# Gpsimd down-projection dequantisation: persistent staging buffers and earlier scheduling of half the chunks

A Trainium2 kernel in raw Bass, reviewed for correctness before it was run.

## The reference

~~~python
import numpy as np
import jax
import jax.numpy as jnp
def _softmax(x, axis=-1):
    return jax.nn.softmax(x, axis=axis)
def _gelu(x):
    return jax.nn.gelu(x, approximate=True)
def _silu(x):
    return jax.nn.silu(x)
def _sigmoid(x):
    return jax.nn.sigmoid(x)
def _layernorm(x, axis=-1, eps=1e-05):
    m = jnp.mean(x, axis=axis, keepdims=True)
    v = jnp.var(x, axis=axis, keepdims=True)
    return (x - m) / jnp.sqrt(v + eps)
def _scatter_add(tgt, idx, src, axis=0):
    return tgt.at[idx].add(src)
def _segment_sum(src, seg, n):
    return jax.ops.segment_sum(src, seg, n)
kernel_name = 'mk_prb_d2_jaxref_r8_eaea96'
def setup_inputs(seed: int=0):
    np.random.seed(seed)
    _w = jnp.asarray
    def _L0_attn_setup():
        import jax, jax.numpy as jnp
        import numpy as np
        N_HEADS = 32
        N_KV_HEADS = 8
        DIM = 512
        HEAD_DIM = DIM // N_HEADS
        N_REP = N_HEADS // N_KV_HEADS
        ROPE_THETA = 10000.0
        def _apply_rope(x):
            seq = x.shape[2]
            hd = x.shape[-1]
            inv_freq = 1.0 / ROPE_THETA ** (jnp.arange(0, hd, 2, dtype=jnp.float32) / hd)
            angles = jnp.arange(seq, dtype=jnp.float32)[:, None] * inv_freq[None, :]
            cos = jnp.cos(angles)[None, None]
            sin = jnp.sin(angles)[None, None]
            x1 = x[..., 0::2]
            x2 = x[..., 1::2]
            r1 = x1 * cos - x2 * sin
            r2 = x1 * sin + x2 * cos
            return jnp.stack([r1, r2], axis=-1).reshape(x.shape)
        key = jax.random.key(seed)
        k1, k2, k3 = jax.random.split(key, 3)
        bs, seq = (1, 256)
        x = jax.random.normal(k1, (bs, seq, DIM), dtype=jnp.float32)
        w_qkv = jax.random.normal(k2, (DIM, HEAD_DIM * (N_HEADS + 2 * N_KV_HEADS)), dtype=jnp.float32) * 0.02
        w_o = jax.random.normal(k3, (N_HEADS * HEAD_DIM, DIM), dtype=jnp.float32) * 0.02
        return {'x': x, 'w_qkv': w_qkv, 'w_o': w_o}
    _L0_attn_in = _L0_attn_setup()
    def _L0_ffn_setup():
        import jax, jax.numpy as jnp
        import numpy as np
        NUM_EXPERTS = 4
        HIDDEN = 512
        RANK = 8
        ALPHA = 8.0
        SCALE = ALPHA / RANK
        key = jax.random.key(seed)
        ks = jax.random.split(key, 6)
        B, T, H, E, R = (4, 512, HIDDEN, NUM_EXPERTS, RANK)
        x = jax.random.normal(ks[0], (B, T, H), dtype=jnp.float32)
        W_up = jax.random.normal(ks[1], (H, H), dtype=jnp.float32) / np.sqrt(H)
        gate_w = jax.random.normal(ks[2], (E, H), dtype=jnp.float32) / np.sqrt(H)
        expert_bias = jnp.zeros((E,), dtype=jnp.float32)
        lora_A = jax.random.normal(ks[3], (E, R, H), dtype=jnp.float32) / np.sqrt(H)
        lora_B = jax.random.normal(ks[4], (E, H, R), dtype=jnp.float32) * 0.01
        return {'x': x, 'W_up': W_up, 'gate_w': gate_w, 'expert_bias': expert_bias, 'lora_A': lora_A, 'lora_B': lora_B}
    _L0_ffn_in = _L0_ffn_setup()
    def _L1_attn_setup():
        import jax, jax.numpy as jnp
        import numpy as np
        H = 32
        HKV = 8
        D = 512
        HD = D // H
        S = 128
        MASK_OUT = 0.9
        MIN_REMAIN = 128
        THETA = 10000.0
        def rope_tables(seq_len, hd):
            inv_freq = 1.0 / THETA ** (jnp.arange(0, hd, 2, dtype=jnp.float32) / hd)
            t = jnp.arange(seq_len, dtype=jnp.float32)
            freqs = jnp.outer(t, inv_freq)
            emb = jnp.concatenate([freqs, freqs], axis=-1)
            return (jnp.cos(emb), jnp.sin(emb))
        def rotate_half(x):
            x1, x2 = jnp.split(x, 2, axis=-1)
            return jnp.concatenate([-x2, x1], axis=-1)
        def apply_rope(x, cos, sin):
            return x * cos + rotate_half(x) * sin
        key = jax.random.key(seed)
        k0, k1, k2, k3, k4 = jax.random.split(key, 5)
        hidden_states = jax.random.normal(k0, (1, S, D), jnp.float32)
        Wq = jax.random.normal(k1, (D, D), jnp.float32) * 0.02
        Wk = jax.random.normal(k2, (HKV * HD, D), jnp.float32) * 0.02
        Wv = jax.random.normal(k3, (HKV * HD, D), jnp.float32) * 0.02
        Wo = jax.random.normal(k4, (D, D), jnp.float32) * 0.02
        return {'hidden_states': hidden_states, 'Wq': Wq, 'Wk': Wk, 'Wv': Wv, 'Wo': Wo}
    _L1_attn_in = _L1_attn_setup()
    def _L1_ffn_setup():
        import jax, jax.numpy as jnp
        import numpy as np
        BLOCK = 64
        NF4_CODE = jnp.array([-1.0, -0.6961928009986877, -0.5250730514526367, -0.39491748809814453, -0.28444138169288635, -0.18477343022823334, -0.09105003625154495, 0.0, 0.07958029955625534, 0.16093020141124725, 0.24611230194568634, 0.33791524171829224, 0.44070982933044434, 0.5626170039176941, 0.7229568362236023, 1.0], dtype=jnp.float32)
        def dequant_nf4(q, absmax, shape):
            w = NF4_CODE[q.reshape(-1)]
            w = w.reshape(-1, BLOCK) * absmax[:, None]
            return w.reshape(shape)
        key = jax.random.key(seed)
        ks = jax.random.split(key, 7)
        HD, M = (512, 1792)
        nblk = HD * M // BLOCK
        x = jax.random.normal(ks[0], (2, 256, HD), dtype=jnp.float32)
        gate_q = jax.random.randint(ks[1], (M, HD), 0, 16, dtype=jnp.int32)
        up_q = jax.random.randint(ks[2], (M, HD), 0, 16, dtype=jnp.int32)
        down_q = jax.random.randint(ks[3], (HD, M), 0, 16, dtype=jnp.int32)
        gate_absmax = jax.random.uniform(ks[4], (nblk,), dtype=jnp.float32) * 0.05
        up_absmax = jax.random.uniform(ks[5], (nblk,), dtype=jnp.float32) * 0.05
        down_absmax = jax.random.uniform(ks[6], (nblk,), dtype=jnp.float32) * 0.05
        return {'x': x, 'gate_q': gate_q, 'gate_absmax': gate_absmax, 'up_q': up_q, 'up_absmax': up_absmax, 'down_q': down_q, 'down_absmax': down_absmax}
    _L1_ffn_in = _L1_ffn_setup()
    _d = {'L0_attn_x': _L0_attn_in['x'], 'L0_attn_w_qkv': _L0_attn_in['w_qkv'], 'L0_attn_w_o': _L0_attn_in['w_o'], 'L0_ffn_W_up': _L0_ffn_in['W_up'], 'L0_ffn_gate_w': _L0_ffn_in['gate_w'], 'L0_ffn_expert_bias': _L0_ffn_in['expert_bias'], 'L0_ffn_lora_A': _L0_ffn_in['lora_A'], 'L0_ffn_lora_B': _L0_ffn_in['lora_B'], 'L1_attn_Wq': _L1_attn_in['Wq'], 'L1_attn_Wk': _L1_attn_in['Wk'], 'L1_attn_Wv': _L1_attn_in['Wv'], 'L1_attn_Wo': _L1_attn_in['Wo'], 'L1_ffn_gate_q': _L1_ffn_in['gate_q'], 'L1_ffn_gate_absmax': _L1_ffn_in['gate_absmax'], 'L1_ffn_up_q': _L1_ffn_in['up_q'], 'L1_ffn_up_absmax': _L1_ffn_in['up_absmax'], 'L1_ffn_down_q': _L1_ffn_in['down_q'], 'L1_ffn_down_absmax': _L1_ffn_in['down_absmax']}
    _x0 = _d['L0_attn_x']
    _d['L0_attn_x'] = jax.random.normal(jax.random.fold_in(jax.random.key(seed), 1), (2, 1024, 512), dtype=_x0.dtype)
    del _x0
    return _d
def reference(L0_attn_x, L0_attn_w_qkv, L0_attn_w_o, L0_ffn_W_up, L0_ffn_gate_w, L0_ffn_expert_bias, L0_ffn_lora_A, L0_ffn_lora_B, L1_attn_Wq, L1_attn_Wk, L1_attn_Wv, L1_attn_Wo, L1_ffn_gate_q, L1_ffn_gate_absmax, L1_ffn_up_q, L1_ffn_up_absmax, L1_ffn_down_q, L1_ffn_down_absmax):
    def _L0_attn_ref(x, w_qkv, w_o):
        import jax, jax.numpy as jnp
        import numpy as np
        N_HEADS = 32
        N_KV_HEADS = 8
        DIM = 512
        HEAD_DIM = DIM // N_HEADS
        N_REP = N_HEADS // N_KV_HEADS
        ROPE_THETA = 10000.0
        def _apply_rope(x):
            seq = x.shape[2]
            hd = x.shape[-1]
            inv_freq = 1.0 / ROPE_THETA ** (jnp.arange(0, hd, 2, dtype=jnp.float32) / hd)
            angles = jnp.arange(seq, dtype=jnp.float32)[:, None] * inv_freq[None, :]
            cos = jnp.cos(angles)[None, None]
            sin = jnp.sin(angles)[None, None]
            x1 = x[..., 0::2]
            x2 = x[..., 1::2]
            r1 = x1 * cos - x2 * sin
            r2 = x1 * sin + x2 * cos
            return jnp.stack([r1, r2], axis=-1).reshape(x.shape)
        bs, seq, _ = x.shape
        qkv = x @ w_qkv
        q_sz = N_HEADS * HEAD_DIM
        kv_sz = N_KV_HEADS * HEAD_DIM
        xq = qkv[..., :q_sz].reshape(bs, seq, N_HEADS, HEAD_DIM).transpose(0, 2, 1, 3)
        xk = qkv[..., q_sz:q_sz + kv_sz].reshape(bs, seq, N_KV_HEADS, HEAD_DIM).transpose(0, 2, 1, 3)
        xv = qkv[..., q_sz + kv_sz:].reshape(bs, seq, N_KV_HEADS, HEAD_DIM).transpose(0, 2, 1, 3)
        xq = _apply_rope(xq)
        xk = _apply_rope(xk)
        keys = jnp.repeat(xk, N_REP, axis=1)
        values = jnp.repeat(xv, N_REP, axis=1)
        scale = 1.0 / jnp.sqrt(jnp.float32(HEAD_DIM))
        scores = jnp.einsum('bhsd,bhtd->bhst', xq, keys) * scale
        causal = jnp.tril(jnp.ones((seq, seq), dtype=bool))[None, None]
        scores = jnp.where(causal, scores, -jnp.inf)
        probs = jax.nn.softmax(scores, axis=-1)
        out = jnp.einsum('bhst,bhtd->bhsd', probs, values)
        out = out.transpose(0, 2, 1, 3).reshape(bs, seq, N_HEADS * HEAD_DIM)
        return out @ w_o
    def _L0_ffn_ref(x, W_up, gate_w, expert_bias, lora_A, lora_B):
        import jax, jax.numpy as jnp
        import numpy as np
        NUM_EXPERTS = 4
        HIDDEN = 512
        RANK = 8
        ALPHA = 8.0
        SCALE = ALPHA / RANK
        B, T, H = x.shape
        E = gate_w.shape[0]
        x_flat = x.reshape(-1, H)
        logits = x_flat @ gate_w.T + expert_bias
        top1 = jnp.argmax(logits, axis=-1)
        one_hot = jax.nn.one_hot(top1, E, dtype=x_flat.dtype)
        base_out = jnp.einsum('bth,oh->bto', x, W_up)
        z = jnp.einsum('nh,erh->ner', x_flat, lora_A)
        d = jnp.einsum('ner,ehr->neh', z, lora_B) * SCALE
        delta = jnp.einsum('neh,ne->nh', d, one_hot)
        return base_out + delta.reshape(B, T, H)
    def _L1_attn_ref(hidden_states, Wq, Wk, Wv, Wo):
        import jax, jax.numpy as jnp
        import numpy as np
        H = 32
        HKV = 8
        D = 512
        HD = D // H
        S = 128
        MASK_OUT = 0.9
        MIN_REMAIN = 128
        THETA = 10000.0
        def rope_tables(seq_len, hd):
            inv_freq = 1.0 / THETA ** (jnp.arange(0, hd, 2, dtype=jnp.float32) / hd)
            t = jnp.arange(seq_len, dtype=jnp.float32)
            freqs = jnp.outer(t, inv_freq)
            emb = jnp.concatenate([freqs, freqs], axis=-1)
            return (jnp.cos(emb), jnp.sin(emb))
        def rotate_half(x):
            x1, x2 = jnp.split(x, 2, axis=-1)
            return jnp.concatenate([-x2, x1], axis=-1)
        def apply_rope(x, cos, sin):
            return x * cos + rotate_half(x) * sin
        B, Sq, Dm = hidden_states.shape
        dtype = hidden_states.dtype
        neg = jnp.finfo(dtype).min
        q = (hidden_states @ Wq.T).reshape(B, Sq, H, HD).transpose(0, 2, 1, 3)
        k = (hidden_states @ Wk.T).reshape(B, Sq, HKV, HD).transpose(0, 2, 1, 3)
        v = (hidden_states @ Wv.T).reshape(B, Sq, HKV, HD).transpose(0, 2, 1, 3)
        rep = H // HKV
        k = jnp.repeat(k, rep, axis=1)
        v = jnp.repeat(v, rep, axis=1)
        cos, sin = rope_tables(Sq, HD)
        qr = apply_rope(q, cos, sin)
        kr = apply_rope(k, cos, sin)
        draft = jnp.einsum('bhqd,bhkd->bhqk', qr, kr)
        qi = jnp.arange(Sq)
        ki = jnp.arange(Sq)
        causal_future = qi[:, None] < ki[None, :]
        draft = draft + jnp.where(causal_future, neg, jnp.asarray(0.0, dtype))
        num_remain = max(min(Sq, MIN_REMAIN), Sq - int(Sq * MASK_OUT))
        _, draft_indices = jax.lax.top_k(draft, num_remain)
        mask = jnp.full((B, H, Sq, Sq), neg, dtype)
        b_idx = jnp.arange(B)[:, None, None, None]
        h_idx = jnp.arange(H)[None, :, None, None]
        s_idx = jnp.arange(Sq)[None, None, :, None]
        mask = mask.at[b_idx, h_idx, s_idx, draft_indices].set(0.0)
        mask = jnp.where(causal_future[None, None, :, :], neg, mask)
        scores = jnp.einsum('bhqd,bhkd->bhqk', qr, kr) / np.sqrt(HD).astype(np.float32) + mask
        attn = jax.nn.softmax(scores, axis=-1)
        out = jnp.einsum('bhqk,bhkd->bhqd', attn, v)
        out = out.transpose(0, 2, 1, 3).reshape(B, Sq, Dm)
        return out @ Wo.T
    def _L1_ffn_ref(x, gate_q, gate_absmax, up_q, up_absmax, down_q, down_absmax):
        import jax, jax.numpy as jnp
        import numpy as np
        BLOCK = 64
        NF4_CODE = jnp.array([-1.0, -0.6961928009986877, -0.5250730514526367, -0.39491748809814453, -0.28444138169288635, -0.18477343022823334, -0.09105003625154495, 0.0, 0.07958029955625534, 0.16093020141124725, 0.24611230194568634, 0.33791524171829224, 0.44070982933044434, 0.5626170039176941, 0.7229568362236023, 1.0], dtype=jnp.float32)
        def dequant_nf4(q, absmax, shape):
            w = NF4_CODE[q.reshape(-1)]
            w = w.reshape(-1, BLOCK) * absmax[:, None]
            return w.reshape(shape)
        HD = x.shape[-1]
        M = gate_q.shape[0]
        Wg = dequant_nf4(gate_q, gate_absmax, (M, HD))
        Wu = dequant_nf4(up_q, up_absmax, (M, HD))
        Wd = dequant_nf4(down_q, down_absmax, (HD, M))
        g = jnp.einsum('bsh,mh->bsm', x, Wg)
        u = jnp.einsum('bsh,mh->bsm', x, Wu)
        h = jax.nn.silu(g) * u
        return jnp.einsum('bsm,hm->bsh', h, Wd)
    x = L0_attn_x
    xn = _layernorm(x, axis=-1)
    x = x + _L0_attn_ref(xn, L0_attn_w_qkv, L0_attn_w_o) + _L0_ffn_ref(xn, L0_ffn_W_up, L0_ffn_gate_w, L0_ffn_expert_bias, L0_ffn_lora_A, L0_ffn_lora_B)
    xn = _layernorm(x, axis=-1)
    x = x + _L1_attn_ref(xn, L1_attn_Wq, L1_attn_Wk, L1_attn_Wv, L1_attn_Wo) + _L1_ffn_ref(xn, L1_ffn_gate_q, L1_ffn_gate_absmax, L1_ffn_up_q, L1_ffn_up_absmax, L1_ffn_down_q, L1_ffn_down_absmax)
    return x
_drawn_inputs = setup_inputs
def setup_inputs(seed=0):
    import zlib
    import numpy as np
    out = dict(_drawn_inputs(seed))
    spreads = {'L0_ffn_expert_bias': (0.0, 0.8)}
    factors = {'L0_attn_w_qkv': 4.79,
     'L0_attn_w_o': 4.596,
     'L0_ffn_gate_w': 3.43,
     'L0_ffn_lora_A': 2.962,
     'L0_ffn_lora_B': 2.942,
     'L1_attn_Wq': 4.896,
     'L1_attn_Wk': 4.914,
     'L1_attn_Wv': 3.362,
     'L1_attn_Wo': 3.416,
     'L1_ffn_gate_absmax': 4.48,
     'L1_ffn_up_absmax': 4.539,
     'L1_ffn_down_absmax': 4.529}
    for name, (base, spread) in spreads.items():
        noise = np.random.default_rng([zlib.crc32(name.encode()), seed]).standard_normal(out[name].shape)
        drawn = base * np.exp(spread * noise) if base else spread * noise
        out[name] = jnp.asarray(drawn.astype(out[name].dtype))
    for name, factor in factors.items():
        out[name] = (out[name] * factor).astype(out[name].dtype)
    return out
~~~

## The kernel before

This version passed the check below.

Parts that the change does not touch are left out, as marked.

~~~python
from contextlib import ExitStack
import concourse.bass as bass
from concourse import mybir
F32 = mybir.dt.float32
BF16 = mybir.dt.bfloat16
I32 = mybir.dt.int32
ALU = mybir.AluOpType
ACT = mybir.ActivationFunctionType
AX = mybir.AxisListType
P = 128
T = 2048
D = 512
KC = D // P
NT = T // P
SEQ = 1024
NB = SEQ // P
H, KV, HD = 32, 8, 16
HALF = HD // 2
QK = (H + KV) * HD
QKV = QK + KV * HD
RB = QK // P
NE, NR = 4, 8
M = 1792
MC = M // P
TOP = 128
WINDOW = 8
WAVES = 32
NEG = -1.0e30
TAKEN = -3.0e38
NTILE = 2 * NB
SCOL = [P * j * (j + 1) // 2 for j in range(NB + 1)]
TB = 4
TW = T // TB
DQ = M // 4
CREDIT = 64
ONE_DMA = 16
POOL_JOINS = 4
def kernel_program(nc, poly, x, wqkv0, wo0, wup, gate_lora, expert_bias, lora_b, wqkv1, wo1,
                   gate_q, gate_am, up_q, up_am, down_q, down_am,
                   rope_cos, rope_sin, ident, causal, quantile, kappa, out):
    qkT = [nc.dram_tensor(f"qkT_{l}", [3, 2, QK, SEQ], BF16, kind="Internal").ap() for l in (0, 1)]
    v_d = [nc.dram_tensor(f"v_rows_{l}", [2, SEQ, KV * HD], F32, kind="Internal").ap() for l in (0, 1)]
    o_d = [nc.dram_tensor(f"attended_{l}", [WAVES, SEQ, 2 * HD], F32, kind="Internal").ap() for l in (0, 1)]
    xT_d = nc.dram_tensor("xT_rows", [P, KC, T], F32, kind="Internal").ap()
    w_d = nc.dram_tensor("gate_up_weights", [2, KC, P, M], F32, kind="Internal").ap()
    wd_d = nc.dram_tensor("down_weights", [MC, P, D], F32, kind="Internal").ap()
    ctx = ExitStack()
    with ctx:
        sems = {}
        def sem(name):
            if name not in sems:
                sems[name] = ctx.enter_context(nc.semaphore(name))
            return sems[name]
        def sb(c, name, shape, dt=F32):
            return c.enter_context(nc.sbuf_tensor(name, shape, dt))
        resid = sb(ctx, "resid", [P, NT, D])
        identf = sb(ctx, "identf", [P, P])
        identb = sb(ctx, "identb", [P, P], BF16)
        fold = sb(ctx, "fold", [P, HD])
        causalf = sb(ctx, "causalf", [P, P])
        causalb = sb(ctx, "causalb", [P, P], BF16)
        banks = ctx.enter_context(nc.psum_tensor("banks", [P, 8, 512], F32))
        def stand_alone(eng):
            eng.wait_ge(sem("started"), 1)
# ... lines 65 to 67 left out
        def credit(eng, l, *names):
            for n in names:
                eng.sem_inc(sem(f"{n}_{l}"), CREDIT)
        def barrier(eng, n):
            own = "pool_phase_ended" if eng is nc.gpsimd else "phase_ended"
            eng.drain().then_inc(sem(own), 1)
            eng.wait_ge(sem("phase_ended"), 4 * n)
            if n >= POOL_JOINS:
                eng.wait_ge(sem("pool_phase_ended"), n - POOL_JOINS + 1)
        def token_tile(i):
            return resid[:, bass.ds(i, 1), :].rearrange("p a n -> p (a n)")
        def over_tiles(eng, body):
            for seq in range(2):
                with eng.Fori(0, NB // 2 - seq) as t:
                    for k in range(2):
                        body(t * 2 + (k + seq * NB), t * 2 + k, seq, k, False)
            for k in range(2):
                body(NT - 2 + k, NB - 2 + k, 1, k, k == 1)
        def over_waves(eng, wave):
            with eng.Fori(0, WAVES // 2 - 1) as t:
                for k in range(2):
                    wave(t * 2 + k, k, 2)
            wave(WAVES - 2, 0, 1)
            wave(WAVES - 1, 1, 0)
        def project_buffers(c, l):
            b = {}
# ... lines 94 to 125 left out
        QKV_PS = banks[:, 0:2, :].rearrange("p a n -> p (a n)")
        UP_PS = banks[:, 2, :]
        TX_PS = banks[:, 3, :].rearrange("p (c n) -> p c n", c=KC)
        TR_PS = banks[:, 4:6, :].rearrange("p a n -> p (a n)")[:, 0:QK].rearrange("p (c n) -> p c n", c=RB)
        GL_PS = banks[:, 6, 0:NE + NE * NR]
        ZT_PS = banks[0:NE * NR, 7, 0:P]
        N_WEIGHTS = [9, 3]
        N_STORES = [4, 5]
        def slot_stores(l, i, k):
            return (i - k) * 8 * N_STORES[l]
        def project_sync(eng, l, b, wqkv):
# ... lines 137 to 150 left out
            for dst, src in loads:
                eng.dma_start(dst, src).then_inc(s("weights_in"), 16)
            def body(i, pos, seq, k, last):
                eng.wait_ge(sem(f"parts_ready_{l}"), CREDIT + i + 1)
                stand_alone(eng)
                for part in range(3):
                    dst = qkT[l][part, seq].rearrange("(c p) t -> p c t", p=P)
                    eng.dma_start(dst[:, :, bass.ts(pos, P)], b["parts", k][:, part]).then_inc(s(f"stored{k}"), 16)
                if l == 1:
                    eng.wait_ge(sem(f"xT_ready_{l}"), CREDIT + i + 1)
                    stand_alone(eng)
                eng.wait_ge(sem(f"qkv_free_{l}"), CREDIT + i + 1)
                stand_alone(eng)
                eng.dma_start(v_d[l][seq][bass.ts(pos, P), :], b["v", k][:, :]).then_inc(s(f"stored{k}"), 16)
                if l == 1:
                    eng.dma_start(xT_d[:, :, bass.ts(i, P)], b["xT", k][:, :, :]).then_inc(s(f"stored{k}"), 16)
                elif not (isinstance(i, int)):
                    eng.wait_ge(sem("x_used_0"), CREDIT + i + 1)
                    stand_alone(eng)
                    eng.dma_start(b["xin", k][:, :], x[bass.ts(i + 2, P), :]).then_inc(s(f"x_in{k}"), 16)
            over_tiles(eng, body)
            for k in range(2):
                eng.wait_ge(sem(f"stored{k}_{l}"), ONE_DMA + slot_stores(l, NT + k, k))
        def project_tensor(pe, l, b):
# ... lines 175 to 181 left out
            transpose_x(0, 0)
            def body(i, pos, seq, k, last):
                pe.wait_ge(sem(f"xT_ready_{l}"), CREDIT + i + 1)
                pe.wait_ge(sem(f"qkv_free_{l}"), CREDIT + i)
# ... lines 186 to 213 left out
        def project_scalar(act, l, b):
# ... lines 215 to 224 left out
            copy_x(0, 0)
            def body(i, pos, seq, k, last):
                if not last:
                    head(i + 1, 1 - k)
# ... lines 229 to 239 left out
        def project_vector(v, l, b):
# ... lines 241 to 272 left out
            norm(0, 0)
            def body(i, pos, seq, k, last):
                if not last:
                    norm(i + 1, 1 - k)
# ... lines 277 to 294 left out
                if l == 0:
# ... lines 296 to 309 left out
                    dve.tensor_tensor(b["zm", k][:, :].rearrange("p (e r) -> p e r", e=NE),
                                      GL_PS[:, NE:].rearrange("p (e r) -> p e r", e=NE),
                                      b["oh"][:, :].rearrange("p (e a) -> p e a", a=1).to_broadcast([P, NE, NR]),
                                      ALU.mult).then_inc(sem("zm_ready_0"), 1)
                v.wait_ge(sem(f"part1_ready_{l}"), CREDIT + i + 1)
# ... lines 315 to 324 left out
            over_tiles(v, body)
        def dequantise(eng, e, q, am, res, sign, mag, acc):
            def op(*a):
                e.tensor_scalar(*a)
                eng.drain()
            def op2(*a):
                e.tensor_tensor(*a)
                eng.drain()
            op(mag, q, 1.0, -7.5, ALU.mult, ALU.add)
            op(sign, mag, 2.0, 1.0, ALU.mult, ALU.mult)
            op(sign, sign, 1.0, -1.0, ALU.min, ALU.max)
            op2(mag, mag, sign, ALU.mult)
            op(mag, mag, 1.0, -4.0, ALU.mult, ALU.add)
            for y, co in ((acc, poly[0]), (res, poly[1])):
                op(y, mag, co[0], co[1], ALU.mult, ALU.add)
                for c in co[2:]:
                    op2(y, y, mag, ALU.mult)
                    op(y, y, 1.0, c, ALU.mult, ALU.add)
            op2(acc, acc, sign, ALU.mult)
            op2(res, res, acc, ALU.add)
            op2(res, res, am, ALU.mult)
        def dequantise_gate_up(pool, b):
            nc.gpsimd.memset(b["token"][:, :], 0.0)
            pool.drain()
            for m, (q_d, am_d) in enumerate(((gate_q, gate_am), (up_q, up_am))):
                with pool.Fori(0, KC) as c:
                    for u in range(4):
                        k, n = u % 2, (c + m * KC) * 2 + u // 2
                        cols = slice(u * DQ, (u + 1) * DQ)
                        pool.dma_start(b["q", k][:, :], q_d[bass.ts(c, P), cols]).then_inc(sem(f"dq_moved{k}"), 16)
                        for h in range(2):
                            pool.dma_start(b["am", k][64 * h:64 * h + 64, :],
                                           am_d[bass.ds(c * 2 + h, 1), cols].to_broadcast([64, DQ])
                                           ).then_inc(sem(f"dq_moved{k}"), 16)
                        pool.wait_ge(sem(f"dq_moved{k}"), n * 64 + 48)
                        nc.gpsimd.tensor_tensor(b["token"][:, :], b["token"][:, :], b["token"][:, :], ALU.mult)
                        dequantise(pool, nc.gpsimd, b["q", k][:, :], b["am", k][:, :], b["res", k][:, :],
                                   b["sign"][:, :], b["mag"][:, :], b["acc"][:, :])
                        pool.dma_start(w_d[m][bass.ds(c, 1), :, cols].rearrange("a p n -> (a p) n"),
                                       b["res", k][:, :]).then_inc(sem(f"dq_moved{k}"), 16)
            for k in range(2):
                pool.wait_ge(sem(f"dq_moved{k}"), 64 * 4 * KC)
        def attend_buffers(c, l):
            b = {}
            for k in range(2):
                b["K", k] = sb(c, f"K{l}{k}", [P, SEQ], BF16)
                b["Q", k] = sb(c, f"Q{l}{k}", [P, 2, SEQ], BF16)
                b["V", k] = sb(c, f"V{l}{k}", [P, NB, 32])
                b["O", k] = sb(c, f"O{l}{k}", [P, NB, 2 * HD])
                b["OT", k] = sb(c, f"OT{l}{k}", [P, 4, P])
                b["sum", k] = sb(c, f"sum{l}{k}", [P, 2, NB])
                b["rsum", k] = sb(c, f"rsum{l}{k}", [P, 2, NB])
                b["PT", k] = sb(c, f"PT{l}{k}", [P, NB, P])
                b["nmax", k] = sb(c, f"nmax{l}{k}", [P, 2, NB])
                b["P", k] = sb(c, f"P{l}{k}", [P, SEQ])
            b["zeroV"] = sb(c, f"zeroV{l}", [P, 32])
            if l == 1:
                for k in range(2):
                    b["S", k] = sb(c, f"S{k}", [P, 2, SCOL[NB]])
                    for n in STATE:
                        b[n, k] = sb(c, f"{n}{k}", [P, 2, NB])
                    b["junk", k] = sb(c, f"junk{k}", [P, SEQ], BF16)
                for n in [f"{e}{n}" for e in "pv" for n in range(1, 9)] + ["theta", "half", "minus", "cols"]:
                    b[n] = sb(c, n, [P, 2, NB])
                for k in range(3):
                    b["Y", k] = sb(c, f"Y{k}", [P, SEQ])
                b["E"] = sb(c, "E", [P, SCOL[NB]])
                b["top8"] = sb(c, "top8", [P, 2, NB, 8])
                b["pick"] = sb(c, "pick", [P, 2, NB, 8])
                b["iota8"] = sb(c, "iota8", [P, 8])
                b["dw_q"] = sb(c, "dw_q", [P, D // 2], I32)
                for n in ("am", "res", "sign", "mag", "acc"):
                    b[f"dw_{n}"] = sb(c, f"dw_{n}", [P, D // 2])
                b["token"] = sb(c, "token", [P, 1])
                b["after"] = sb(c, "after", [P, 2, NB, 8])
                b["settled"] = sb(c, "settled", [P, 2, NB])
                b["open"] = sb(c, "open", [P, 32])
                b["openT"] = sb(c, "openT", [P, 32])
                b["row"] = sb(c, "row", [P, 1])
                b["any"] = sb(c, "any", [1, 1], I32)
                b["quant"] = sb(c, "quant", [P, NB])
                b["kappa"] = sb(c, "kappa", [P, NB])
            return b
        STATE = ("max", "ssq", "t", "nt", "cnt", "lo", "clo", "hi", "chi", "kap", "blo", "bhi")
        def width(j):
            return P * (j + 1)
        ACT_PASSES = 4 * 2 * (NB - 1) + NB - 1
        def s_ps(n):
            return banks[:, 2 * (n % 2):2 * (n % 2) + 2, :].rearrange("p a n -> p (a n)")
        def pt_ps(m):
            return banks[:, 4 + m % 2, :].rearrange("p (c q) -> p c q", c=4)
        OT_PS = banks[:, 6, :].rearrange("p (a q) -> p a q", a=4)
        OQ_PS = banks[:, 7, 0:4 * HD].rearrange("p (a d) -> p a d", a=4)
        HALVES = [1 if j < 4 else 2 for j in range(NB)]
        PT_AT = [sum((HALVES * 2)[:n]) for n in range(NTILE + 1)]
        PT_WAVE = PT_AT[NTILE]
        def attend_sync(eng, l, b):
            def s(n):
                return sem(f"{n}_{l}")
            credit_dma(eng, f"o_out0_{l}", f"o_out1_{l}")
            if l == 1:
                eng.dma_start(b["quant"][:, :], quantile).then_inc(sem("tables_in"), 16)
                eng.dma_start(b["kappa"][:, :], kappa).then_inc(sem("tables_in"), 16)
            with eng.Fori(0, 2) as q:
                with eng.Fori(0, KV) as g:
                    for k in range(2):
                        w = (q * KV + g) * 2 + k
                        eng.wait_ge(sem(f"s_done_{l}"), CREDIT + (w - 1) * NTILE)
                        stand_alone(eng)
                        for part in range(3):
                            rows = qkT[l][part][bass.ds(q, 1)].rearrange("a r t -> (a r) t")
                            kr = rows[bass.ds(g * HD + H * HD, HD), :]
                            qr = rows[bass.ds(g * 4 * HD + k * 2 * HD, 2 * HD), :].rearrange("(h d) t -> d h t", d=HD)
                            for rep in range(3 if part < 2 else 2):
                                at = (3 * part + rep) * HD
# ... lines 440 to 443 left out
                        stand_alone(eng)
                        vr = v_d[l][bass.ds(q, 1)].rearrange("a (c p) d -> (a p) c d", p=P)
                        eng.dma_start(b["V", k][:, :, 0:HD], vr[:, :, bass.ds(g * HD, HD)]).then_inc(s(f"v_in{k}"), 16)
            for k in range(2):
                eng.wait_ge(sem(f"o_out{k}_{l}"), ONE_DMA + 16 * WAVES // 2)
        def attend_tensor(pe, l, b):
            def scores(n, k, w):
# ... lines 451 to 528 left out
        def attend_scalar(act, l, b):
# ... lines 530 to 559 left out
            NJ = NB - 1
            PASS = 2 * NJ
            def square(n, k, w):
                r, j = divmod(n, NB)
                if j:
                    act.wait_ge(sem("s_stored_1"), CREDIT + w * NTILE + (n + 1))
                    one(k, w, 0, r, j, ACT.Square, j * P, "ssq", None)
            def one(k, w, p, r, j, func, cols, result, bias):
                n = p * PASS + r * NJ + j - 1
                act.wait_ge(sem("act_pass_1"), CREDIT + w * ACT_PASSES + (n - 1))
# ... lines 570 to 635 left out
        def bracket(eng, e, b, tmp, k, rs, signed):
            target = TOP - 3.5
            up, down, dlo, dclo, dhi, dchi, move, step = (b[f"{tmp}{n}"][:, rs, 1:NB] for n in range(1, 9))
            c = {n: b[n, k][:, rs, 1:NB] for n in STATE}
            ts, tt = e.tensor_scalar, e.tensor_tensor
            cnt = b["cnt", k][:, signed, 1:NB]
            tt(cnt, cnt, b["cols"][:, signed, 1:NB], ALU.add)
            eng.drain()
            tt(cnt, cnt, b["half"][:, signed, 1:NB], ALU.mult)
            eng.drain()
            ts(up, c["cnt"], TOP + 0.25, None, ALU.is_gt)
            ts(down, c["cnt"], TOP - WINDOW + 0.75, None, ALU.is_lt)
            ts(step, c["cnt"], 1.0, -target, ALU.mult, ALU.add)
            ends = ((dlo, c["t"], c["lo"], up), (dclo, c["cnt"], c["clo"], up),
                    (dhi, c["t"], c["hi"], down), (dchi, c["cnt"], c["chi"], down))
            for d, new, old, _ in ends:
                tt(d, new, old, ALU.subtract)
# ... lines 653 to 656 left out
            tt(c["blo"], c["blo"], up, ALU.add)
            tt(c["bhi"], c["bhi"], down, ALU.add)
            tt(move, up, down, ALU.add)
            eng.drain()
            for d, _, old, _ in ends:
# ... lines 662 to 667 left out
            tt(off, c["lo"], c["t"], ALU.subtract)
            ts(ahead, c["clo"], 1.0, -target, ALU.mult, ALU.add)
            eng.drain()
            ts(both, both, 1.0, 1.0, ALU.min, ALU.mult)
            tt(span, span, ahead, ALU.mult)
            ts(counts, counts, 1.0, 1.0, ALU.max, ALU.mult)
            tt(off, off, step, ALU.subtract)
            eng.drain()
            if eng is nc.gpsimd:
                tt(counts, counts, b["minus"][:, rs, 1:NB], ALU.pow)
            else:
                e.reciprocal(counts, counts)
            eng.drain()
            tt(span, span, counts, ALU.mult)
            eng.drain()
            tt(span, span, off, ALU.add)
            eng.drain()
            tt(span, span, both, ALU.mult)
            eng.drain()
            tt(step, step, span, ALU.add)
            eng.drain()
            tt(step, step, move, ALU.mult)
            eng.drain()
            tt(c["t"], c["t"], step, ALU.add)
            eng.drain()
            if eng is nc.gpsimd:
                ts(c["nt"], c["t"], -1.0, None, ALU.mult)
                eng.drain()
        def attend_gpsimd(pool, b):
            g = nc.gpsimd
            PASS = 2 * (NB - 1)
            credit(pool, 1, "t_ready", "t4_ready")
            g.memset(b["token"][:, :], 0.0)
            g.memset(b["half"][:, :, :], 0.5)
            g.memset(b["minus"][:, :, :], -1.0)
            for j in range(1, NB):
                g.memset(b["cols"][:, :, j:j + 1], float(width(j)))
            pool.drain()
            pool.wait_ge(sem("att_consts_1"), 1)
            pool.wait_ge(sem("tables_in"), 32)
            def load_down(c, k):
                cols = slice(k * D // 2, (k + 1) * D // 2)
                pool.dma_start(b["dw_q"][:, :], down_q[bass.ts(c, P), cols]).then_inc(sem("dw_moved"), 16)
                for h in range(2):
                    pool.dma_start(b["dw_am"][64 * h:64 * h + 64, :],
                                   down_am[bass.ds(c * 2 + h, 1), cols].to_broadcast([64, D // 2])
                                   ).then_inc(sem("dw_moved"), 16)
            def down(c, k):
                w = c * 2 + k
                pool.wait_ge(sem("dw_moved"), w * 64 + 48)
                g.tensor_tensor(b["token"][:, :], b["token"][:, :], b["token"][:, :], ALU.mult)
                dequantise(pool, g, *(b[f"dw_{n}"][:, :] for n in ("q", "am", "res", "sign", "mag", "acc")))
                pool.dma_start(wd_d[bass.ds(c, 1), :, k * D // 2:(k + 1) * D // 2].rearrange("a p n -> (a p) n"),
                               b["dw_res"][:, :]).then_inc(sem("dw_moved"), 16)
            def wave(w, k):
                for r in range(2):
                    rs = slice(r, r + 1)
                    pool.wait_ge(sem("act_pass_1"), CREDIT + w * ACT_PASSES + (r + 1) * (NB - 1))
                    stand_alone(pool)
                    u1 = b["p1"][:, rs, 1:NB]
                    g.tensor_tensor(u1, b["ssq", k][:, rs, 1:NB], b["half"][:, rs, 1:NB], ALU.pow)
                    for n in ("blo", "bhi", "lo", "hi", "clo", "chi"):
                        g.memset(b[n, k][:, rs, 1:NB], 0.0)
                    pool.drain()
                    for name, tab in (("t", "quant"), ("kap", "kappa")):
                        g.tensor_tensor(b[name, k][:, rs, 1:NB], u1,
                                        b[tab][:, 1:NB].rearrange("p (a n) -> p a n", a=1), ALU.mult)
                    pool.drain()
                    g.tensor_scalar(b["nt", k][:, rs, 1:NB], b["t", k][:, rs, 1:NB], -1.0, None, ALU.mult)
                    pool.drain()
                    pool.sem_inc(sem("t_ready_1"), 1)
                for rnd in range(3):
                    for r in range(2):
                        pool.wait_ge(sem("act_pass_1"), CREDIT + w * ACT_PASSES + (rnd + 1) * PASS + (r + 1) * (NB - 1))
                        stand_alone(pool)
                        bracket(pool, g, b, "p", k, slice(r, r + 1), slice(r, r + 1))
                        if rnd < 2:
                            pool.sem_inc(sem("t_ready_1"), 1)
                        else:
                            pool.sem_inc(sem("t4_ready_1"), 1)
            with pool.Fori(0, MC) as t:
                for k in range(2):
                    load_down(t, k)
                    wave(t * 2 + k, k)
                    down(t, k)
            with pool.Fori(MC, WAVES // 2) as t:
                for k in range(2):
                    wave(t * 2 + k, k)
            pool.wait_ge(sem("dw_moved"), 64 * 2 * MC)
        def attend_vector(v, l, b):
            dve = nc.vector
            def out_rows(m, k, w):
                r, j0 = (4 * m) // NB, (4 * m) % NB
                v.wait_ge(sem(f"rows_done_{l}"), CREDIT + w * 4 + (m + 1))
                if l == 0:
                    v.wait_ge(sem("p_ready_0"), CREDIT + w * NTILE + (4 * m + 4))
                dve.reciprocal(b["rsum", k][:, r, j0:j0 + 4], b["sum", k][:, r, j0:j0 + 4])
                v.drain()
                if m == 0:
                    v.wait_ge(sem(f"o_out{k}_{l}"), ONE_DMA + (w - k) * 8)
                dve.tensor_tensor(b["O", k][:, j0:j0 + 4, r * HD:(r + 1) * HD], OQ_PS,
                                  b["rsum", k][:, r, j0:j0 + 4].rearrange("p (a o) -> p a o", o=1).to_broadcast([P, 4, HD]),
                                  ALU.mult)
                v.drain().then_inc(sem(f"oq_read_{l}"), 1)
                v.sem_inc(sem(f"o_ready_{l}"), 1)
            for k in range(2):
                dve.memset(b["V", k][:, :, HD:32], 0.0)
            dve.memset(b["zeroV"][:, :], 0.0)
            if l == 0:
                credit(v, l, "max_ready", "oq_read", "o_ready", "pt_used0")
                v.drain().then_inc(sem("att_consts_0"), 1)
                def maxes(n, k, w):
                    r, j = divmod(n, NB)
# ... lines 781 to 957 left out
        def output_sync(eng, l, b, wo):
# ... lines 959 to 965 left out
            def store(i, k):
                if l == 1:
                    eng.wait_ge(sem("y_added_1"), CREDIT + i + 1)
                    stand_alone(eng)
                    eng.dma_start(out[bass.ts(i, P), :], b["res", k][:, :]).then_inc(sem(f"out{k}"), 16)
            for k in range(2):
                load(k, 0, k)
# ... lines 973 to 989 left out
        def output_tensor(pe, l, b):
# ... lines 991 to 998 left out
            turn(0, 0)
            def body(i, pos, seq, k, last):
                if not last:
                    turn(i + 1, 1 - k)
# ... lines 1003 to 1009 left out
        def output_scalar(act, l, b):
            credit(act, l, "oT_ready")
            def body(i, pos, seq, k, last):
                act.wait_ge(sem(f"o_turned_{l}"), CREDIT + i + 1)
                act.wait_ge(sem(f"y_done_{l}"), CREDIT + i - 1)
                nc.scalar.activation(b["oT", k][:, :, :], ot_bank(k), ACT.Copy).then_inc(sem(f"oT_ready_{l}"), 1)
            over_tiles(act, body)
        def output_vector(v, l, b):
            credit(v, l, "y_added")
            def body(i, pos, seq, k, last):
                v.wait_ge(sem(f"y_done_{l}"), CREDIT + i + 1)
                if l == 1:
                    v.wait_ge(sem(f"out{k}"), ONE_DMA + (i - k) * 8)
                dst = b["res", k][:, :] if l else token_tile(i)
                nc.vector.tensor_tensor(dst, banks[:, 2 + k, :], token_tile(i), ALU.add)
                v.drain().then_inc(sem(f"y_added_{l}"), 1)
            over_tiles(v, body)
        def ffn_buffers(c):
            b = {}
            b["w"] = sb(c, "w_gu", [P, 2, KC, M])
            b["wd"] = sb(c, "w_down", [P, MC, D])
            b["h"] = sb(c, "h", [P, MC, TW])
            for k in range(2):
                b["x", k] = sb(c, f"ffn_x{k}", [P, KC, TW])
                b["sil", k] = sb(c, f"sil{k}", [P, TW])
            return b
        def ffn_sync(eng, b):
            def load_x(k, tb):
                eng.dma_start(b["x", k][:, :, :], xT_d[:, :, tb * TW:(tb + 1) * TW]).then_inc(sem(f"ffx_in{k}"), 16)
            load_x(0, 0)
            for n in range(MC // 2):
                cols = slice(n * 2 * P, (n + 1) * 2 * P)
                for u in range(2):
                    eng.dma_start(b["w"][:, u, :, cols],
                                  w_d[u].rearrange("c p n -> p c n")[:, :, cols]).then_inc(sem(f"w_in{n}"), 16)
            load_x(1, 1)
            eng.dma_start(b["wd"][:, :, :], wd_d.rearrange("c p n -> p c n")).then_inc(sem("wd_in"), 16)
            for k in range(2):
                eng.wait_ge(sem("gu_done_f"), CREDIT + (k + 1) * MC)
                stand_alone(eng)
                load_x(k, k + 2)
        def ffn_tensor(pe, b):
            credit(pe, "f", "gu_done", "down_done")
            with pe.Fori(0, TB // 2) as t:
                for k in range(2):
                    tb = t * 2 + k
                    pe.wait_ge(sem(f"ffx_in{k}"), t * 16 + 16)
                    for m in range(MC):
                        pe.wait_ge(sem(f"w_in{m // 2}"), 16 * 2)
                        pe.wait_ge(sem("h_ready_f"), CREDIT + tb * MC + (m - 1))
                        for u in range(2):
                            for c in range(KC):
# ... lines 1062 to 1064 left out
                    pe.wait_ge(sem("wd_in"), 16)
                    pe.wait_ge(sem("h_ready_f"), CREDIT + (tb + 1) * MC)
                    for a in range(TW // P):
                        pe.wait_ge(sem("down_added_f"), CREDIT + tb * (TW // P) + (a - 3))
                        for m in range(MC):
                            mm = nc.tensor.matmul(banks[:, 4 + a, :], b["h"][:, m, a * P:(a + 1) * P], b["wd"][:, m, :],
                                                  start=(m == 0), stop=(m == MC - 1))
                        mm.then_inc(sem("down_done_f"), 1)
        def ffn_scalar(act, b):
            credit(act, "f", "sil_ready")
            with act.Fori(0, TB) as tb:
                for m in range(MC):
                    act.wait_ge(sem("gu_done_f"), CREDIT + tb * MC + (m + 1))
                    act.wait_ge(sem("h_ready_f"), CREDIT + tb * MC + (m - 1))
                    nc.scalar.activation(b["sil", m % 2][:, :], banks[:, m % 2, :], ACT.Silu).then_inc(sem("sil_ready_f"), 1)
        def ffn_vector(v, b):
            dve = nc.vector
            credit(v, "f", "h_ready", "down_added")
            with v.Fori(0, TB) as tb:
                for m in range(MC):
                    v.wait_ge(sem("sil_ready_f"), CREDIT + tb * MC + (m + 1))
                    v.wait_ge(sem("down_done_f"), CREDIT + tb * (TW // P))
                    dve.tensor_tensor(b["h"][:, m, :], banks[:, 2 + m % 2, :], b["sil", m % 2][:, :],
                                      ALU.mult).then_inc(sem("h_ready_f"), 1)
                for a in range(TW // P):
                    i = tb * (TW // P) + a
                    v.wait_ge(sem("down_done_f"), CREDIT + i + 1)
                    dve.tensor_tensor(token_tile(i), banks[:, 4 + a, :], token_tile(i), ALU.add).then_inc(
                        sem("down_added_f"), 1)
        layers = [(wqkv0, wo0), (wqkv1, wo1)]
        dq_ctx = ExitStack()
        dq = {}
        for k in range(2):
            dq["q", k] = sb(dq_ctx, f"dq_q{k}", [P, DQ], I32)
            dq["am", k] = sb(dq_ctx, f"dq_am{k}", [P, DQ])
            dq["res", k] = sb(dq_ctx, f"dq_res{k}", [P, DQ])
        for n in ("sign", "mag", "acc"):
            dq[n] = sb(dq_ctx, f"dq_{n}", [P, DQ])
        dq["token"] = sb(dq_ctx, "dq_token", [P, 1])
        bufs = {}
        for l in (0, 1):
            for name, make in (("project", project_buffers), ("attend", attend_buffers)):
                with ExitStack() as c:
                    bufs[name, l] = make(c, l)
            if l == 1:
                with ExitStack() as c:
                    bufs["ffn"] = ffn_buffers(c)
            with ExitStack() as c:
                bufs["output", l] = output_buffers(c, l)
            if l == 0:
                dq_ctx.close()
        block = ctx.enter_context(nc.Block())
        @block.sync
        def _(sp):
            sp.sem_inc(sem("started"), 1)
            for l, (wqkv, wo) in enumerate(layers):
                project_sync(sp, l, bufs["project", l], wqkv)
                barrier(sp, 4 * l + 1)
                attend_sync(sp, l, bufs["attend", l])
                barrier(sp, 4 * l + 2)
                if l == 1:
                    ffn_sync(sp, bufs["ffn"])
                barrier(sp, 4 * l + 3)
                output_sync(sp, l, bufs["output", l], wo)
                barrier(sp, 4 * l + 4)
        @block.tensor
        def _(pe):
            for l in (0, 1):
                project_tensor(pe, l, bufs["project", l])
                barrier(pe, 4 * l + 1)
                attend_tensor(pe, l, bufs["attend", l])
                barrier(pe, 4 * l + 2)
                if l == 1:
                    ffn_tensor(pe, bufs["ffn"])
                barrier(pe, 4 * l + 3)
                output_tensor(pe, l, bufs["output", l])
                barrier(pe, 4 * l + 4)
        @block.scalar
        def _(act):
            for l in (0, 1):
                project_scalar(act, l, bufs["project", l])
                barrier(act, 4 * l + 1)
                attend_scalar(act, l, bufs["attend", l])
                barrier(act, 4 * l + 2)
                if l == 1:
                    ffn_scalar(act, bufs["ffn"])
                barrier(act, 4 * l + 3)
                output_scalar(act, l, bufs["output", l])
                barrier(act, 4 * l + 4)
        @block.vector
        def _(v):
            for l in (0, 1):
                project_vector(v, l, bufs["project", l])
                barrier(v, 4 * l + 1)
                attend_vector(v, l, bufs["attend", l])
                barrier(v, 4 * l + 2)
                if l == 1:
                    ffn_vector(v, bufs["ffn"])
                barrier(v, 4 * l + 3)
                output_vector(v, l, bufs["output", l])
                barrier(v, 4 * l + 4)
        @block.gpsimd
        def _(pool):
            dequantise_gate_up(pool, dq)
            for n in range(POOL_JOINS, 6):
                barrier(pool, n)
            attend_gpsimd(pool, bufs["attend", 1])
            for n in range(6, 9):
                barrier(pool, n)
NF4 = [-1.0, -0.6961928009986877, -0.5250730514526367, -0.39491748809814453, -0.28444138169288635,
       -0.18477343022823334, -0.09105003625154495, 0.0, 0.07958029955625534, 0.16093020141124725,
       0.24611230194568634, 0.33791524171829224, 0.44070982933044434, 0.5626170039176941,
       0.7229568362236023, 1.0]
def shape_constants():
    import numpy as np
    from math import erf, exp, pi
    inv = (np.float32(1.0) / np.float32(10000.0) ** (np.arange(0, HD, 2, dtype=np.float32) / np.float32(HD))).astype(np.float32)
    angle = np.arange(SEQ, dtype=np.float32)[:, None] * inv[None, :]
    cos, sin = (np.float32(0.5) * f(angle).astype(np.float32) for f in (np.cos, np.sin))
    def normal_quantile(q):
        lo, hi = -10.0, 10.0
        for _ in range(60):
            mid = (lo + hi) / 2
            if 0.5 + 0.5 * erf(mid / 2 ** 0.5) < q:
                lo = mid
            else:
                hi = mid
        return lo
    quantile, kappa = np.zeros((P, NB), np.float32), np.zeros((P, NB), np.float32)
    for j in range(1, NB):
        for p in range(P):
            length = j * P + p + 1
            z = -normal_quantile((TOP - 4.0) / length)
            quantile[p, j] = z / (j * P) ** 0.5
# ... lines 1199 to 1208 left out
def lay_out(a):
    import numpy as np
    c = np.ascontiguousarray
    return {
# ... lines 1213 to 1221 left out
        "up_q": c(a["L1_ffn_up_q"].T), "up_am": c(a["L1_ffn_up_absmax"].reshape(M, D // 64).T),
        "down_q": c(a["L1_ffn_down_q"].T), "down_am": c(a["L1_ffn_down_absmax"].reshape(D, M // 64).T),
    }
def kernel(**inputs):
    import numpy as np
    import concourse.bacc as bacc
    from concourse.bass_utils import run_bass_kernel_spmd
    constants, poly = shape_constants()
    arrays = {**lay_out({k: np.asarray(v) for k, v in inputs.items()}), **constants}
    nc = bacc.Bacc("TRN2", target_bir_lowering=False, num_devices=1)
    args = {n: nc.dram_tensor(f"in_{n}", a.shape, mybir.dt.from_np(a.dtype), kind="ExternalInput").ap()
            for n, a in arrays.items()}
    out = nc.dram_tensor("out_y", (T, D), F32, kind="ExternalOutput").ap()
# ... lines 1235 to 1238 left out
~~~

## The change

The down-projection weights were dequantised entirely by Gpsimd between the attention waves of layer 1, where the engine also runs the threshold search. This version gives that dequantisation its own long-lived SBUF buffers and runs the first `DOWN_EARLY = 7` of the 14 chunks earlier. Three run after the gate/up weights during layer 0, and four run while layer 1 projects. The other seven chunks stay interleaved with waves 0 to 13, which lightens the attention phase.

~~~diff
--- before.py
+++ after.py
@@ -33,8 +33,9 @@
 TW = T // TB
 DQ = M // 4
 CREDIT = 64
 ONE_DMA = 16
+DOWN_EARLY = 7
 POOL_JOINS = 4
 def kernel_program(nc, poly, x, wqkv0, wo0, wup, gate_lora, expert_bias, lora_b, wqkv1, wo1,
                    gate_q, gate_am, up_q, up_am, down_q, down_am,
                    rope_cos, rope_sin, ident, causal, quantile, kappa, out):
@@ -391,12 +392,8 @@
                 b["E"] = sb(c, "E", [P, SCOL[NB]])
                 b["top8"] = sb(c, "top8", [P, 2, NB, 8])
                 b["pick"] = sb(c, "pick", [P, 2, NB, 8])
                 b["iota8"] = sb(c, "iota8", [P, 8])
-                b["dw_q"] = sb(c, "dw_q", [P, D // 2], I32)
-                for n in ("am", "res", "sign", "mag", "acc"):
-                    b[f"dw_{n}"] = sb(c, f"dw_{n}", [P, D // 2])
-                b["token"] = sb(c, "token", [P, 1])
                 b["after"] = sb(c, "after", [P, 2, NB, 8])
                 b["settled"] = sb(c, "settled", [P, 2, NB])
                 b["open"] = sb(c, "open", [P, 32])
                 b["openT"] = sb(c, "openT", [P, 32])
@@ -692,34 +689,37 @@
             eng.drain()
             if eng is nc.gpsimd:
                 ts(c["nt"], c["t"], -1.0, None, ALU.mult)
                 eng.drain()
-        def attend_gpsimd(pool, b):
+        def load_down(pool, b, c, k):
+            cols = slice(k * D // 2, (k + 1) * D // 2)
+            pool.dma_start(b["q"][:, :], down_q[bass.ts(c, P), cols]).then_inc(sem("dw_moved"), 16)
+            for h in range(2):
+                pool.dma_start(b["am"][64 * h:64 * h + 64, :],
+                               down_am[bass.ds(c * 2 + h, 1), cols].to_broadcast([64, D // 2])
+                               ).then_inc(sem("dw_moved"), 16)
+        def dequantise_down(pool, b, c, k):
+            pool.wait_ge(sem("dw_moved"), (c * 2 + k) * 64 + 48)
+            nc.gpsimd.tensor_tensor(b["token"][:, :], b["token"][:, :], b["token"][:, :], ALU.mult)
+            dequantise(pool, nc.gpsimd, *(b[n][:, :] for n in ("q", "am", "res", "sign", "mag", "acc")))
+            pool.dma_start(wd_d[bass.ds(c, 1), :, k * D // 2:(k + 1) * D // 2].rearrange("a p n -> (a p) n"),
+                           b["res"][:, :]).then_inc(sem("dw_moved"), 16)
+        def down_chunks(pool, b, first, last):
+            with pool.Fori(first, last) as c:
+                for k in range(2):
+                    load_down(pool, b, c, k)
+                    dequantise_down(pool, b, c, k)
+        def attend_gpsimd(pool, b, dw):
             g = nc.gpsimd
             PASS = 2 * (NB - 1)
             credit(pool, 1, "t_ready", "t4_ready")
-            g.memset(b["token"][:, :], 0.0)
             g.memset(b["half"][:, :, :], 0.5)
             g.memset(b["minus"][:, :, :], -1.0)
             for j in range(1, NB):
                 g.memset(b["cols"][:, :, j:j + 1], float(width(j)))
             pool.drain()
             pool.wait_ge(sem("att_consts_1"), 1)
             pool.wait_ge(sem("tables_in"), 32)
-            def load_down(c, k):
-                cols = slice(k * D // 2, (k + 1) * D // 2)
-                pool.dma_start(b["dw_q"][:, :], down_q[bass.ts(c, P), cols]).then_inc(sem("dw_moved"), 16)
-                for h in range(2):
-                    pool.dma_start(b["dw_am"][64 * h:64 * h + 64, :],
-                                   down_am[bass.ds(c * 2 + h, 1), cols].to_broadcast([64, D // 2])
-                                   ).then_inc(sem("dw_moved"), 16)
-            def down(c, k):
-                w = c * 2 + k
-                pool.wait_ge(sem("dw_moved"), w * 64 + 48)
-                g.tensor_tensor(b["token"][:, :], b["token"][:, :], b["token"][:, :], ALU.mult)
-                dequantise(pool, g, *(b[f"dw_{n}"][:, :] for n in ("q", "am", "res", "sign", "mag", "acc")))
-                pool.dma_start(wd_d[bass.ds(c, 1), :, k * D // 2:(k + 1) * D // 2].rearrange("a p n -> (a p) n"),
-                               b["dw_res"][:, :]).then_inc(sem("dw_moved"), 16)
             def wave(w, k):
                 for r in range(2):
                     rs = slice(r, r + 1)
                     pool.wait_ge(sem("act_pass_1"), CREDIT + w * ACT_PASSES + (r + 1) * (NB - 1))
@@ -744,14 +744,14 @@
                         if rnd < 2:
                             pool.sem_inc(sem("t_ready_1"), 1)
                         else:
                             pool.sem_inc(sem("t4_ready_1"), 1)
-            with pool.Fori(0, MC) as t:
+            with pool.Fori(0, MC - DOWN_EARLY) as t:
                 for k in range(2):
-                    load_down(t, k)
+                    load_down(pool, dw, t + DOWN_EARLY, k)
                     wave(t * 2 + k, k)
-                    down(t, k)
-            with pool.Fori(MC, WAVES // 2) as t:
+                    dequantise_down(pool, dw, t + DOWN_EARLY, k)
+            with pool.Fori(MC - DOWN_EARLY, WAVES // 2) as t:
                 for k in range(2):
                     wave(t * 2 + k, k)
             pool.wait_ge(sem("dw_moved"), 64 * 2 * MC)
         def attend_vector(v, l, b):
@@ -1091,8 +1091,11 @@
                     v.wait_ge(sem("down_done_f"), CREDIT + i + 1)
                     dve.tensor_tensor(token_tile(i), banks[:, 4 + a, :], token_tile(i), ALU.add).then_inc(
                         sem("down_added_f"), 1)
         layers = [(wqkv0, wo0), (wqkv1, wo1)]
+        dw = {"q": sb(ctx, "dw_q", [P, D // 2], I32), "token": sb(ctx, "dw_token", [P, 1])}
+        for n in ("am", "res", "sign", "mag", "acc"):
+            dw[n] = sb(ctx, f"dw_{n}", [P, D // 2])
         dq_ctx = ExitStack()
         dq = {}
         for k in range(2):
             dq["q", k] = sb(dq_ctx, f"dq_q{k}", [P, DQ], I32)
@@ -1165,11 +1168,15 @@
                 barrier(v, 4 * l + 4)
         @block.gpsimd
         def _(pool):
             dequantise_gate_up(pool, dq)
-            for n in range(POOL_JOINS, 6):
-                barrier(pool, n)
-            attend_gpsimd(pool, bufs["attend", 1])
+            nc.gpsimd.memset(dw["token"][:, :], 0.0)
+            pool.drain()
+            down_chunks(pool, dw, 0, 3)
+            barrier(pool, POOL_JOINS)
+            down_chunks(pool, dw, 3, DOWN_EARLY)
+            barrier(pool, POOL_JOINS + 1)
+            attend_gpsimd(pool, bufs["attend", 1], dw)
             for n in range(6, 9):
                 barrier(pool, n)
 NF4 = [-1.0, -0.6961928009986877, -0.5250730514526367, -0.39491748809814453, -0.28444138169288635,
        -0.18477343022823334, -0.09105003625154495, 0.0, 0.07958029955625534, 0.16093020141124725,
~~~

## The check

The check is the build for the chip, then a run in the instruction-level simulator with its race detector on. The run must end, and the outputs must be finite and agree with the reference within bounds. The ways it can end:

A. it passes
B. a data race: two accesses to the same memory (SBUF, PSUM or DRAM) that nothing orders, a PSUM bank conflict among them
C. a semaphore race: a wait that different increments can meet, or an increment or clear that is not ordered with a wait and can change what the wait sees
D. deadlock or hang: instructions wait on each other for ever, whether the build finds the cycle, the simulator stops, or the run times out
E. NaN or inf turns up in an output or on the way
F. wrong values: finite, but they differ from the reference by more than the check allows
G. a read of memory that was never written or still holds another tile's data, or an access out of bounds
H. the build refuses the kernel: no space, an operand or instruction that the hardware rules do not allow, or a check of the builder such as low-precision accumulation
I. the chip stops the program with an error

## The review, before the run

**Staging buffer `res`, the most exposed one.** It is single-buffered: `dequantise_down` starts a store from `b["res"]`, and the next piece writes `res` again. In `down_chunks` no wave now separates the two.
- The guard is `pool.wait_ge(sem("dw_moved"), (c * 2 + k) * 64 + 48)`.
- With w = 2c+k, each piece adds 3×16 for loads and 16 for its store.
- Without the store of piece w−1, the counter can reach at most 64w−16+48 = 64w+32, below 64w+48. The wait therefore needs every DMA issued so far, and no partial mix of increments can meet it.

**`q` and `am`.** The next `load_down` overwrites them directly after the previous store is issued. `q` is last read by the first `op`, and `am` by the final `op2(res, res, am, ALU.mult)`. Each of these ends with `eng.drain()`, and the DMAs are issued by the same engine afterwards. The old loop had the same adjacency between `down(t, 0)` and `load_down(t, 1)`.

**Counts across the pieces.**
- `down_chunks(pool, dw, 0, 3)` covers w = 0..5 and `down_chunks(pool, dw, 3, DOWN_EARLY)` covers w = 6..13.
- The attention loop uses `t + DOWN_EARLY` for t = 0..6, so c = 7..13 and w = 14..27.
- Each chunk is handled once, in increasing order. The last store brings the counter to 28×64 = 1792, which is the final `64 * 2 * MC`.
- The first wait in attention is 14×64+48 = 944, against 14 finished pieces plus three loads.
- Waves run 0..13 and then 14..31, so all 32 remain and the `act_pass_1` and `t_ready_1` counts are unchanged.

**Barriers.** Pool still joins 4, 5, 6, 7 and 8 exactly once each, giving `pool_phase_ended` 1 to 5. The source `dw["res"]` and target `wd_d` of a store issued before barrier 4 or 5 are touched by nobody else then. The `wd_d` read in `ffn_sync` follows barrier 6, which Pool reaches only after the 1792 wait.

**Aliasing.** The `dw` tensors come from `ctx`, ahead of `dq_ctx`, so they stay live through every phase and share no bytes with the project, attend, output or ffn buffers. That is required, because Pool now uses them during layer 0 and layer 1 projection. `dq` is released for layer 1. Its last use precedes barrier 4, and `dequantise_gate_up` ends by waiting for 64·16 on both `dq_moved` semaphores. Closing order stays last-in first-out.

**SBUF space.** `ctx` holds about 34 KB per partition, and `dw` adds 6 KB.
- Attention of layer 1 needs about 151 KB without `dw`, so the total is about 191 KB. That matches the previous total, because the buffers only moved.
- The ffn phase grows to about 176 KB.
- Layer 0 attention with `dq` is about 94 KB.
- All are below the roughly 208 KiB the Trainium skill (SBUF — State Buffer) gives as usable on trn2.

**Uninitialised reads.** `dw["token"]` is memset and drained in the Pool block before the first `down_chunks`. The old memset in `attend_gpsimd` is gone along with the old tensor. The shown code has no other user of `b["token"]` in attention. `q`, `am`, `sign`, `mag`, `acc` and `res` are all written before they are read.

**Indices and dynamic expressions.** `bass.ts(t + 7, P)` reaches row 13·128+127 = 1791, inside M = 1792. `bass.ds(c * 2 + h, 1)` reaches 27 of 28 rows. Shifted loop values of this form already appear, as in `bass.ts(i + 2, P)` and `(i - k) * 8 * N_STORES[l]`. A nonzero `Fori` start was also used before.

**Arithmetic.** The argument order into `dequantise` is the same and the polynomial is untouched, so the `wd_d` values are identical. PSUM is not involved.

**Least trusted place.** The tight `down_chunks` loop around the reused `res`. The full-total wait closes it.

Chances: A 94%, B 2%, C 1%, D 1%, E 0.3%, F 0.5%, G 0.4%, H 0.7%, I 0.1%.

Forecast: A.

## The result

The version passed the check.

## An earlier try

An earlier version of this change failed with a data race:

~~~text
RaceCondition: Single-core race (core 0)
READ(dw_token) without proper synchronization with prior op WRITE(dw_token) which is Pool instruction #1258, but this READ is only synchronized with Pool instructions through #1256.
Prior Instruction I-12785 :  PL Memset wait:S[dq_moved1]>=1024 out=[dt.float32@dw_token_set:[[1, 128], [1, 1]]] mode=Const constant=0 
Current Instruction I-12817 :  PL TensorTensor wait:S[dw_moved]>=R[Pool_tmp_12814] out=[dt.float32@dw_token_set:[[1, 128], [1, 1]]] in=[dt.float32@dw_token_set:[[1, 128], [1, 1]], dt.float32@dw_token_set:[[1, 128], [1, 1]]] op=AluOpType.mult 
Prior Instruction Traceback:
  File
~~~

From that version to this one:

~~~diff
--- before.py
+++ after.py
@@ -1164,18 +1164,19 @@
                 if l == 1:
                     ffn_vector(v, bufs["ffn"])
                 barrier(v, 4 * l + 3)
                 output_vector(v, l, bufs["output", l])
                 barrier(v, 4 * l + 4)
         @block.gpsimd
         def _(pool):
             dequantise_gate_up(pool, dq)
             nc.gpsimd.memset(dw["token"][:, :], 0.0)
+            pool.drain()
             down_chunks(pool, dw, 0, 3)
             barrier(pool, POOL_JOINS)
             down_chunks(pool, dw, 3, DOWN_EARLY)
             barrier(pool, POOL_JOINS + 1)
             attend_gpsimd(pool, bufs["attend", 1], dw)
             for n in range(6, 9):
                 barrier(pool, n)
 NF4 = [-1.0, -0.6961928009986877, -0.5250730514526367, -0.39491748809814453, -0.28444138169288635,
        -0.18477343022823334, -0.09105003625154495, 0.0, 0.07958029955625534, 0.16093020141124725,
~~~

## Why

**The token, where the earlier try broke.** `dw["token"]` is written by `nc.gpsimd.memset(dw["token"][:, :], 0.0)`. It is first read by the token `tensor_tensor` in `dequantise_down`. Both run on Pool, in program order, and between them come three DMA issues and a wait on `dw_moved`.

The earlier try had all of that but no `pool.drain()` after the memset, and the race detector refused it. The READ of `dw_token` was "only synchronized with Pool instructions through #1256", while the memset was #1258. So neither program order on one engine nor a wait on DMAs issued after the memset counted as completion of the memset.

The printed wait on the memset, `S[dq_moved1]>=1024`, is 64·4·4, the last wait of `dequantise_gate_up`. That wait covers gate/up transfers, which were issued before the memset. The added drain is the only difference between the two versions, and with it the check passes.

The old code had a drain for the same purpose: the `pool.drain()` after the memsets in `attend_gpsimd`. When the memset moved to the Pool block, that drain stayed behind.

**The single `res` buffer.** In `down_chunks` the store of one piece is followed at once by the next piece. For piece w = 2c+k, the DMAs issued before its wait are 3(w+1) loads and w stores. That is 16·(4w+3) = 64w+48, exactly the number in `(c * 2 + k) * 64 + 48`.

With no increment of the previous store the counter can reach only 64w+32, and while that store is unfinished it stays below 64w+48. The wait therefore covers every outstanding transfer, and `res` is free before it is written. Waiting for 64w+32 instead would let the loads and the earlier stores meet the count with the previous store still running (not run).

**Reloading `q` and `am`.** Each `op` and `op2` in `dequantise` ends with `eng.drain()`. The last readers have finished before the store and the next loads are issued. The same drains complete `res` before its store.

**Split counts.** The early ranges give w = 0 to 5 and 6 to 13. `t + DOWN_EARLY` gives w = 14 to 27. The 28 pieces bring `dw_moved` to 1792 = `64 * 2 * MC`. Passing plain `t` in the attention loop would repeat chunks 0 to 6 and leave 7 to 13 unwritten (not run).

**Lifetime.** Pool now uses the buffers in layer 0 and during both attention and projection of layer 1. Allocating `dw` from `ctx` keeps its bytes away from the phase buffers. Left in `attend_buffers`, they could have shared space with another phase's tensors (not run).

**Consumer of `wd_d`.** Pool drains into barrier 6 only after the 1792 wait. Its barriers 4, 5 and 6 raise `pool_phase_ended` to 3. The others need `n - POOL_JOINS + 1` = 3 at n = 6, before `ffn_sync` reads `wd_d`.

**Not settled.** The earlier run stopped at the token report, so it tests none of the other places separately. The token is never passed to `dequantise`, and no run shows whether its race could have changed an output.

## On a chip

The pass does not show whether the earlier chunks cost time on a chip: barrier 4 now also waits for three chunks on Pool, and Pool-issued DMAs need descriptors that Gpsimd cannot write while a two-port Vector instruction holds the shared SBUF port. The first part rests on the code, the second on the Trainium skill (SBUF — State Buffer); no chip run is shown.

## The review in hindsight

The forecast was right. The step that decided the place where the earlier try failed was "`dw["token"]` is memset and drained in the Pool block before the first `down_chunks`".

That line was right; its weakness is in how it was filed and how little it explained. It stood under uninitialised reads, as a matter of whether the bytes had been written. The drain's actual work is ordering: it completes the memset for a later read on the same engine. The review did not say that the following loads and the wait on `dw_moved` give no such order, and it gave "Least trusted place" to `res`.

The `res` argument itself was sound: 64w+32 against 64w+48 closes it. The counts up to 1792 and the barrier argument for `wd_d` also hold.

## What to carry to other kernels

When an initialising write moves to another place in a kernel, check that a drain or wait still stands between it and its first read there, and that writes left behind keep theirs: here the old drain still serves the other memsets in `attend_gpsimd`. In the earlier run neither program order on Pool nor a semaphore of DMAs issued afterwards counted as ordering the read behind the write. For a single staging buffer with several DMAs on one semaphore, check that the wait equals the total of everything issued so far, so that no partial mix can meet it.
